# A change to a kernel

A Trainium2 kernel in Tile for eight cores. Each change is traced through the code before it is run; then its result is given, and at the end why.

## The inputs

From the reference program:

~~~python
kernel_name = 'mk_seq_preln_d1_jaxref_r8_98e748'
_drawn_inputs = setup_float32
def setup_float32(seed: int=0):
    np.random.seed(seed)
    _w = jnp.asarray
    def _L0_attn_setup():
        import jax, jax.numpy as jnp
        import numpy as np
        FEATS = 128
        HEAD = 16
        HEAD_DIM = FEATS // HEAD
        EPS = 1e-12
        def _l2norm(t):
            n = jnp.sqrt(jnp.sum(t * t, axis=-1, keepdims=True))
            return t / jnp.maximum(n, EPS)
        key = jax.random.key(0)
        ks = jax.random.split(key, 10)
        s = 0.02
        inp = {'x': jax.random.normal(ks[0], (4, 256, FEATS), dtype=jnp.float32), 'Wq': jax.random.normal(ks[1], (FEATS, FEATS), dtype=jnp.float32) * s, 'bq': jnp.zeros((FEATS,), dtype=jnp.float32), 'Wk': jax.random.normal(ks[2], (FEATS, FEATS), dtype=jnp.float32) * s, 'bk': jnp.zeros((FEATS,), dtype=jnp.float32), 'Wv': jax.random.normal(ks[3], (FEATS, FEATS), dtype=jnp.float32) * s, 'bv': jnp.zeros((FEATS,), dtype=jnp.float32), 'Wo': jax.random.normal(ks[4], (FEATS, FEATS), dtype=jnp.float32) * s, 'bo': jnp.zeros((FEATS,), dtype=jnp.float32), 'm': jnp.full((HEAD,), 0.5, dtype=jnp.float32)}
        return inp
    _L0_attn_in = _L0_attn_setup()
    def _L0_ffn_setup():
        import jax, jax.numpy as jnp
        import numpy as np
        B, S, H, E, K = (4, 256, 128, 8, 2)
        F = 4 * H
        key = jax.random.key(0)
        ks = jax.random.split(key, 6)
        s_h = 1.0 / np.sqrt(H)
        s_f = 1.0 / np.sqrt(F)
        return {'x': jax.random.normal(ks[0], (B, S, H), dtype=jnp.float32), 'Wg': jax.random.uniform(ks[1], (E, H), minval=-s_h, maxval=s_h, dtype=jnp.float32), 'w1': jax.random.uniform(ks[2], (E, H, F), minval=-s_h, maxval=s_h, dtype=jnp.float32), 'b1': jax.random.uniform(ks[3], (E, F), minval=-s_h, maxval=s_h, dtype=jnp.float32), 'w2': jax.random.uniform(ks[4], (E, F, H), minval=-s_f, maxval=s_f, dtype=jnp.float32), 'b2': jax.random.uniform(ks[5], (E, H), minval=-s_f, maxval=s_f, dtype=jnp.float32)}
    _L0_ffn_in = _L0_ffn_setup()
    _d = {'L0_attn_x': _L0_attn_in['x'], 'L0_attn_Wq': _L0_attn_in['Wq'], 'L0_attn_bq': _L0_attn_in['bq'], 'L0_attn_Wk': _L0_attn_in['Wk'], 'L0_attn_bk': _L0_attn_in['bk'], 'L0_attn_Wv': _L0_attn_in['Wv'], 'L0_attn_bv': _L0_attn_in['bv'], 'L0_attn_Wo': _L0_attn_in['Wo'], 'L0_attn_bo': _L0_attn_in['bo'], 'L0_attn_m': _L0_attn_in['m'], 'L0_ffn_Wg': _L0_ffn_in['Wg'], 'L0_ffn_w1': _L0_ffn_in['w1'], 'L0_ffn_b1': _L0_ffn_in['b1'], 'L0_ffn_w2': _L0_ffn_in['w2'], 'L0_ffn_b2': _L0_ffn_in['b2']}
    _x0 = _d['L0_attn_x']
    _d['L0_attn_x'] = jax.random.normal(jax.random.fold_in(jax.random.key(0), 1), (16, 256, 128), dtype=_x0.dtype)
    del _x0
    return _d
def setup_float32(seed=0):
    import zlib
    import numpy as np
    out = dict(_drawn_inputs(seed))
    spreads = {'L0_attn_bq': (0.0, 0.597),
     'L0_attn_bk': (0.0, 0.298),
     'L0_attn_bv': (0.0, 0.297),
     'L0_attn_bo': (0.0, 0.1),
     'L0_attn_m': (0.5, 0.6)}
    factors = {'L0_attn_Wk': 3.393, 'L0_attn_Wv': 3.557, 'L0_ffn_b1': 8.0, 'L0_ffn_b2': 6.768}
    for name, (base, spread) in spreads.items():
        noise = np.random.default_rng([zlib.crc32(name.encode()), seed]).standard_normal(out[name].shape)
        drawn = base * np.exp(spread * noise) if base else spread * noise
        out[name] = jnp.asarray(drawn.astype(out[name].dtype))
    for name, factor in factors.items():
        out[name] = (out[name] * factor).astype(out[name].dtype)
    return out
def setup_inputs():
    return {k: jnp.asarray(v).astype(jnp.bfloat16) for k, v in setup_float32(0).items()}
~~~

## The kernel

This version passes the check below.

~~~python
import concourse.bass as bass
import concourse.tile as tile
from concourse import mybir
from concourse.libnrt import PhysicalAddress, get_dma_mask_from_physical, logical_to_physical_core_id
F32 = mybir.dt.float32
BF = mybir.dt.bfloat16
ALU = mybir.AluOpType
ACTF = mybir.ActivationFunctionType
AX = mybir.AxisListType
ENG = mybir.EngineType
def input_shard_spec():
    return {"L0_attn_x": (("core_a", "core_b", "hbm"), None, None)}
def kernel(tc: tile.TileContext, ins: dict, outs: list) -> None:
    nc = tc.nc
    ins = {k: v[:] for k, v in ins.items()}
    out = outs[0][:]
    x = ins["L0_attn_x"]
    E, C = 8, 4
    ctx = []
    def pool(name, **kw):
        p = tc.tile_pool(name=name, **kw)
        ctx.append(p)
        return p.__enter__()
    cst = pool("cst", bufs=1)
    wk = pool("wk", bufs=2)
    gp = pool("gp", bufs=3)
    ps = pool("ps", bufs=2, space=bass.MemoryType.PSUM)
    ev_a = cst.tile([128, 7, 256], BF, name="ev_a")
    ev_b = cst.tile([64, 2, 7, 256], BF, name="ev_b")
    ov_a = out.rearrange("(r b) (p j) f -> b p r (j f)", r=8, j=2)[0]
    ov_b = out.rearrange("(r b) (j p t) f -> b j p r (t f)", r=8, j=2, t=2)[1]
    xt = cst.tile([128, 2, 2, 128], BF, name="xt")
    wkqv = cst.tile([128, 3, 128], BF, name="wkqv")
    bkqv = cst.tile([128, 3, 128], BF, name="bkqv")
    wo2 = cst.tile([128, 2, 128], BF, name="wo2")
    bo_bc = cst.tile([128, 128], BF, name="bo_bc")
    bo_col = cst.tile([128, 1], BF, name="bo_col")
    mcol = cst.tile([128, 1], BF, name="mcol")
    wg = cst.tile([8, 128], BF, name="wg")
    b2r = cst.tile([128, 128], BF, name="b2r")
    w1 = cst.tile([128, 8, 512], BF, name="w1")
    w1c = cst.tile([128, 8, 512], BF, name="w1c")
    w1p = cst.tile([128, 8, 512], BF, name="w1p")
    w2 = cst.tile([128, 8, 4, 128], BF, name="w2")
    nc.vector.memset(b2r[:], 0.0)
    w1v = ins["L0_ffn_w1"].rearrange("e h f -> h e f")
    w2v = ins["L0_ffn_w2"].rearrange("e (p c) h -> p e c h", c=4)
    xv = [x.rearrange("b (p j) f -> b p j f", j=2)[0], x.rearrange("b (j p t) f -> b t p j f", j=2, t=2)[1]]
    def bcast(name):
        return ins["L0_attn_" + name].unsqueeze(0).to_broadcast([128, 128])
    nc.sync.dma_start(out=xt[:, 0], in_=xv[0])
    nc.scalar.dma_start(out=wkqv[:, 0, :], in_=ins["L0_attn_Wk"])
    nc.sync.dma_start(out=wkqv[:, 1, :], in_=ins["L0_attn_Wq"])
    nc.sync.dma_start(out=bkqv[:, 0, :], in_=bcast("bk"))
    nc.sync.dma_start(out=bkqv[:, 1, :], in_=bcast("bq"))
    nc.sync.dma_start(out=xt[64:128, 1], in_=xv[1][1])
    nc.sync.dma_start(out=bkqv[:, 2, :], in_=bcast("bv"))
    nc.sync.dma_start(out=bo_col[:], in_=ins["L0_attn_bo"].unsqueeze(1))
    def load_w1(a, b):
        nc.sync.dma_start(out=w1[:, a:b, :], in_=w1v[:, a:b, :])
        nc.sync.dma_start(out=w1c[:, a:b, :], in_=w1v[127:128, a:b, :].to_broadcast([128, b - a, 512]))
    load_w1(0, 1)
    nc.sync.dma_start(out=wg[:], in_=ins["L0_ffn_Wg"])
    nc.sync.dma_start(out=bo_bc[:], in_=bcast("bo"))
    load_w1(1, 2)
    nc.sync.dma_start(out=w1p[127:128, :, :], in_=ins["L0_ffn_b1"].unsqueeze(0))
    nc.sync.dma_start(out=w2[:, 0:2], in_=w2v[:, 0:2])
    load_w1(2, 4)
    load_w1(4, 6)
    nc.sync.dma_start(out=b2r[0:8, :], in_=ins["L0_ffn_b2"])
    nc.sync.dma_start(out=w2[:, 2:4], in_=w2v[:, 2:4])
    load_w1(6, 8)
    nc.sync.dma_start(out=w2[:, 4:6], in_=w2v[:, 4:6])
    nc.sync.dma_start(out=w2[:, 6:8], in_=w2v[:, 6:8])
    guard = tc.manual_schedule(engines={ENG.PE, ENG.Activation, ENG.DVE, ENG.Pool})
    guard.__enter__()
    nc.scalar.preload_act_table_set("natural_log_exp_and_others")
    ones = cst.tile([128, 256], BF, name="ones")
    nc.vector.memset(ones[:, 0:128], 1.0)
    nc.vector.memset(ones[:, 128:256], 1.0)
    nc.gpsimd.dma_start(out=wkqv[:, 2, :], in_=ins["L0_attn_Wv"])
    ident = cst.tile([128, 128], BF, name="ident")
    nc.gpsimd.affine_select(out=ident[:], in_=ones[:, 0:128], pattern=[[1, 128]], compare_op=ALU.is_equal,
                            fill=0.0, base=0, channel_multiplier=-1)
    nc.gpsimd.dma_start(out=xt[0:64, 1], in_=xv[1][0])
    nc.gpsimd.dma_start(out=mcol[:], in_=ins["L0_attn_m"].unsqueeze(1).to_broadcast([16, 8]))
    nc.gpsimd.dma_start(out=wo2[:, 1, :], in_=ins["L0_attn_Wo"])
    blk = cst.tile([128, 16, 8], BF, name="blk")
    nc.gpsimd.affine_select(out=blk[:], in_=ones[:, 0:128].rearrange("p (h d) -> p h d", d=8), pattern=[[-8, 16], [0, 8]],
                            compare_op=ALU.is_ge, fill=0.0, base=0, channel_multiplier=1)
    nc.gpsimd.affine_select(out=blk[:], in_=blk[:], pattern=[[8, 16], [0, 8]],
                            compare_op=ALU.is_ge, fill=0.0, base=7, channel_multiplier=-1)
    cen = cst.tile([128, 128], BF, name="cen")
    mean_m = cst.tile([128, 128], BF, name="mean_m")
    eps = cst.tile([128, 1], F32, name="eps")
    mhalf = cst.tile([128, 2], F32, name="mhalf")
    mone = cst.tile([128, 1], F32, name="mone")
    junk = cst.tile([128, 1], F32, name="junk")
    xT2 = [cst.tile([128, 256], BF, name=f"xT2{b}") for b in range(2)]
    smask = cst.tile([128, 128], F32, name="smask")
    wgt = cst.tile([128, 16], BF, name="wgt")
    th = cst.tile([128, 1], F32, name="th")
    sh = cst.tile([128, 1], F32, name="sh")
    wc = cst.tile([128, 3, 128], BF, name="wc")
    xbo = cst.tile([128, 2, 2, 128], F32, name="xbo")
    xbo_add = lambda b: nc.gpsimd.tensor_tensor(
        xbo[:, b], xt[:, b], bo_bc[:].unsqueeze(1).to_broadcast([128, 2, 128]), ALU.add)
    gbf = [cst.tile([128, 2, 128], BF, name=f"gbf{b}") for b in range(2)]
    def misc(shape, dt, name):
        return ps.tile(shape, dt, name=name, tag="misc", bufs=2)
    def eo(shape, dt, name):
        return ps.tile(shape, dt, name=name, tag="eo", bufs=2)
    def prep(e, eng=None):
        (eng or nc.gpsimd).tensor_tensor(w1p[0:127, e, :], w1[0:127, e, :], w1c[0:127, e, :], ALU.subtract)
    nc.vector.memset(mean_m[:], 1.0 / 128)
    nc.vector.memset(eps[:], 1e-5)
    nc.vector.memset(mhalf[:], -0.5)
    nc.vector.memset(mone[:], -1.0)
    for b in range(2):
        nc.vector.memset(xT2[b][96:128, :], 1.0)
        nc.vector.memset(gbf[b][:], 0.0)
    nc.vector.tensor_scalar(cen[:], ident[:], -1.0 / 128, None, ALU.add)
    p_warm = eo([128, 256], F32, "p_warm")
    def fill(n, w=256):
        for _ in range(n):
            nc.tensor.matmul(p_warm[:, 0:w], ones[:, 0:128], ones[:, 0:w], start=True, stop=True)
    def head_scale_a():
        nc.scalar.activation(th[:], mcol[:], ACTF.Exp, scale=-1.0)
    def head_scale_b1():
        nc.gpsimd.tensor_scalar(th[:], th[:], 1.0, 1e30, ALU.add, ALU.min)
    def head_scale_b2():
        nc.gpsimd.tensor_tensor(th[:], th[:], mone[:], ALU.pow)
    def head_scale_c():
        nc.scalar.activation(sh[:], th[:], ACTF.Exp, scale=-5.545177444479562)
    def head_scale_d():
        nc.gpsimd.tensor_scalar(smask[:], blk[:].rearrange("p h d -> p (h d)"), sh[:], None, ALU.mult)
    mean_wo = cst.tile([128, 1], F32, name="mean_wo")
    def wo_center():
        nc.vector.tensor_reduce(mean_wo[:], wo2[:, 1, :], AX.X, ALU.add)
        nc.gpsimd.tensor_scalar(mean_wo[:], mean_wo[:], 1.0 / 128, None, ALU.mult)
        nc.gpsimd.tensor_scalar(wo2[:, 0, :], wo2[:, 1, :], mean_wo[:], None, ALU.subtract)
    nid8 = cst.tile([8, 8], BF, name="nid8")
    nc.vector.tensor_scalar(nid8[:], ident[:8, :8], -1.0, None, ALU.mult)
    def gate_w_a():
        S[0]["p_wg"] = misc([128, 8], F32, "p_wg")
        nc.tensor.matmul(S[0]["p_wg"][:], wg[:], ident[:8, :8], start=True, stop=False)
        nc.tensor.matmul(S[0]["p_wg"][:], wg[:, 127:128].to_broadcast([8, 128]), nid8[:], start=False, stop=True)
    def gate_w_b():
        nc.vector.tensor_copy(wgt[:, 0:8], S[0]["p_wg"][:])
        nc.vector.tensor_tensor(wgt[:, 8:16], S[0]["p_wg"][:], wgt[:, 0:8], ALU.subtract)
    S = [dict(), dict()]
    def stats(b, j):
        if j == 0:
            S[b]["st"] = wk.tile([128, 2, 6], F32, name="st1")
        nc.vector.bn_stats(out=S[b]["st"][:, j, :], in_=xt[:, b, j, :])
    def aggr(b):
        S[b]["mv"] = wk.tile([128, 2, 2], F32, name="mv1")
        for j in range(2):
            nc.vector.bn_aggr(out=S[b]["mv"][:, j, :], in_=S[b]["st"][:, j, :])
    def tp1(b):
        S[b]["xT"] = wk.tile([128, 256], BF, name="xT")
        S[b]["p_t"] = misc([128, 256], BF, "p_t")
        for j in range(2):
            nc.tensor.transpose(S[b]["p_t"][:, j * 128 : (j + 1) * 128], xt[:, b, j, :], ident[:])
    def tp1_copy(b):
        nc.scalar.copy(S[b]["xT"][:], S[b]["p_t"][:])
    def stds(b):
        s = S[b]
        s["lnv"] = wk.tile([128, 2], F32, name="lnv")
        s["std"] = wk.tile([128, 2], F32, name="std")
        nc.scalar.activation(s["lnv"][:], s["mv"][:, :, 1], ACTF.Ln, bias=eps[:])
        nc.scalar.activation(s["std"][:], s["lnv"][:], ACTF.Exp, scale=0.5)
    def rstds(b):
        s = S[b]
        s["rstd"] = wk.tile([128, 2], F32, name="rstd")
        nc.scalar.activation(s["rstd"][:], s["lnv"][:], ACTF.Exp, scale=-0.5)
    def wc_mm(i):
        S[0]["p_wc"] = (misc if i == 1 else eo)([128, 128], F32, "p_wc")
        nc.tensor.matmul(S[0]["p_wc"][:], cen[:], wkqv[:, i, :], start=True, stop=True)
        nc.vector.tensor_copy(wc[:, i, :], S[0]["p_wc"][:])
    def wc_mm2_pe():
        S[0]["p_wc"] = eo([128, 128], F32, "p_wc")
        nc.tensor.matmul(S[0]["p_wc"][:], cen[:], wkqv[:, 2, :], start=True, stop=True)
    def wc_mm2_dve():
        nc.vector.tensor_copy(wc[:, 2, :], S[0]["p_wc"][:])
    def main_k(b):
        s = S[b]
        s["pk"] = [ps.tile([128, 512], F32, name=f"pk{j}", tag="h", bufs=4) for j in range(2)]
        main_i(b, 0)
    def main_i(b, i):
        for j in range(2):
            nc.tensor.matmul(S[b]["pk"][j][:, i * 128 : (i + 1) * 128], S[b]["xT"][:, j * 128 : (j + 1) * 128],
                             wc[:, i, :], start=(i == 0), stop=False)
    def bias_kq(b, j):
        s = S[b]
        nc.tensor.matmul(s["pk"][j][:, 0:256], s["dg"][:, j, :], bkqv[:, 0:2, :], start=False, stop=True)
    def v_mm(b):
        s = S[b]
        if b == 0:
            pv = misc([128, 2, 128], F32, "pv")
            s["pv"] = [pv[:, j, :] for j in range(2)]
        else:
            s["pv"] = [s["pk"][j][:, 256:384] for j in range(2)]
        for j in range(2):
            nc.tensor.matmul(s["pv"][j], s["xT"][:, j * 128 : (j + 1) * 128], wc[:, 2, :], start=True, stop=False)
            nc.tensor.matmul(s["pv"][j], s["dg"][:, j, :], bkqv[:, 2, :], start=False, stop=True)
    def diag(b, j):
        s = S[b]
        if j == 0:
            s["dg"] = wk.tile([128, 2, 128], BF, name="dg")
        nc.vector.tensor_scalar(s["dg"][:, j, :], ident[:], s["std"][:, j : j + 1], None, ALU.mult)
    def clamp(b):
        s = S[b]
        s["cl"] = wk.tile([128, 2], F32, name="cl")
        nc.vector.tensor_scalar(s["cl"][:], s["rstd"][:], 1e12, None, ALU.mult)
    def norm_sq(b, j):
        s = S[b]
        if j == 0:
            s["sq"] = wk.tile([128, 2, 256], F32, name="sq")
            s["ss"] = wk.tile([128, 2, 32], F32, name="ss")
        nc.scalar.activation(s["sq"][:, j, :], s["pk"][j][:, 0:256], ACTF.Square)
    def norm_red(b, j):
        s = S[b]
        nc.vector.tensor_reduce(s["ss"][:, j, :], s["sq"][:, j, :].rearrange("p (h d) -> p h d", d=8), AX.X, ALU.add)
    def norm_rs_a(b, j=slice(0, 2)):
        ss = S[b]["ss"]
        nc.scalar.activation(ss[:, j], ss[:, j], ACTF.Ln)
    def norm_rs_b(b, j=slice(0, 2)):
        ss = S[b]["ss"]
        nc.scalar.activation(ss[:, j], ss[:, j], ACTF.Exp, scale=-0.5)
    def std_b():
        s = S[1]
        s["std"] = wk.tile([128, 2], F32, name="std")
        nc.scalar.activation(s["std"][:], s["lnv"][:], ACTF.Exp, scale=0.5)
    def norm_mul(b, j):
        s = S[b]
        if j == 0:
            s["kq"] = wk.tile([128, 2, 256], BF, name="kq")
            s["kh"], s["qh"] = s["kq"][:, :, 0:128], s["kq"][:, :, 128:256]
        nc.vector.scalar_tensor_tensor(
            s["kq"][:, j, :].rearrange("p (h d) -> p h d", d=8),
            s["ss"][:, j, :].unsqueeze(2).to_broadcast([128, 32, 8]), s["cl"][:, j : j + 1],
            s["pk"][j][:, 0:256].rearrange("p (h d) -> p h d", d=8), ALU.min, ALU.mult)
    def vcopy(b, j, eng="act"):
        s = S[b]
        if "vv" not in s:
            s["vv"] = wk.tile([128, 2, 128], BF, name="vv")
        if eng == "act":
            nc.scalar.activation(s["vv"][:, j, :], s["pv"][j], ACTF.Copy, scale=s["rstd"][:, j : j + 1])
        else:
            nc.vector.tensor_scalar(s["vv"][:, j, :], s["pv"][j], s["rstd"][:, j : j + 1], None, ALU.mult)
    def q_tp(b):
        s = S[b]
        s["qT"] = wk.tile([128, 256], BF, name="qT")
        s["p_qt"] = misc([128, 256], BF, "p_qt")
        for j in range(2):
            nc.tensor.transpose(s["p_qt"][:, j * 128 : (j + 1) * 128], s["qh"][:, j, :], ident[:])
    def q_copy(b):
        if b:
            nc.vector.tensor_copy(S[b]["qT"][:], S[b]["p_qt"][:])
        else:
            nc.scalar.copy(S[b]["qT"][:], S[b]["p_qt"][:])
    def vk(b):
        s = S[b]
        s["p_vm"] = (eo if b == 0 else misc)([128, 3, 128], F32, "p_vm")
        for j in range(2):
            nc.tensor.matmul(s["p_vm"][:, 0, :], s["vv"][:, j, :], s["kh"][:, j, :], start=(j == 0), stop=(j == 1))
    def vk_mask(b):
        s = S[b]
        s["vkm"] = wk.tile([128, 128], BF, name="vkm")
        nc.vector.tensor_tensor(s["vkm"][:], s["p_vm"][:, 0, :], smask[:], ALU.mult)
    def m_a():
        s = S[0]
        mb = wk.tile([128, 2, 128], BF, name="mb")
        nc.tensor.matmul(s["p_vm"][:, 1, :], s["vkm"][:], wo2[:, 0, :], start=True, stop=True)
        nc.vector.tensor_copy(mb[:, 0, :], s["p_vm"][:, 1, :])
        s["mb"] = mb
    def m_a2():
        s = S[0]
        nc.tensor.matmul(s["p_vm"][:, 2, :], s["vkm"][:], wo2[:, 1, :], start=True, stop=True)
    def m_a3():
        nc.vector.tensor_copy(S[0]["mb"][:, 1, :], S[0]["p_vm"][:, 2, :])
    def yc_pre():
        s = S[0]
        s["p_yc"] = misc([128, 2, 128], F32, "p_yc")
        nc.tensor.matmul(s["p_yc"][:], bo_col[:].to_broadcast([128, 128]), cen[:].unsqueeze(1).to_broadcast([128, 2, 128]),
                         start=True, stop=False)
        for j in range(2):
            nc.tensor.matmul(s["p_yc"][:, j, :], s["xT"][:, j * 128 : (j + 1) * 128], cen[:], start=False, stop=False)
    def yc():
        s = S[0]
        for j in range(2):
            nc.tensor.matmul(s["p_yc"][:, j, :], s["qT"][:, j * 128 : (j + 1) * 128], s["mb"][:, 0, :],
                             start=False, stop=(j == 1))
    def ln2_sq():
        s = S[0]
        s["sqy"] = wk.tile([128, 2, 128], F32, name="sqy")
        s["ssy"] = wk.tile([128, 2], F32, name="ssy")
        for j in range(2):
            nc.scalar.activation(s["sqy"][:, j, :], s["p_yc"][:, j, :], ACTF.Square, accum_out=s["ssy"][:, j : j + 1])
    def ln2_rs():
        s = S[0]
        nc.scalar.activation(s["ssy"][:], s["ssy"][:], ACTF.Ln, scale=1.0 / 128, bias=eps[:])
        norm_rs_a(1)
        nc.scalar.activation(s["ssy"][:], s["ssy"][:], ACTF.Exp, scale=-0.5)
        norm_rs_b(1)
    def ln2_xh(j):
        s = S[0]
        if j == 0:
            s["xh"] = wk.tile([128, 2, 128], BF, name="xh2")
        nc.vector.tensor_scalar(s["xh"][:, j, :], s["p_yc"][:, j, :], s["ssy"][:, j : j + 1], None, ALU.mult)
    def ln2_tp(j):
        s = S[0]
        if j == 0:
            s["p_t2"] = [misc([128, 128], BF, f"p_t2{i}") for i in range(2)]
        nc.tensor.transpose(s["p_t2"][j][:], s["xh"][:, j, :], ident[:])
    def ln2_a2(j):
        nc.vector.tensor_copy(xT2[0][0:127, j * 128 : (j + 1) * 128], S[0]["p_t2"][j][0:127, :])
    def m_b():
        s = S[1]
        s["mb"] = wk.tile([128, 2, 128], BF, name="mb")
        nc.tensor.matmul(s["p_vm"][:, 2, :], s["vkm"][:], wo2[:, 1, :], start=True, stop=True)
    def m_b2():
        nc.vector.tensor_copy(S[1]["mb"][:, 1, :], S[1]["p_vm"][:, 2, :])
    def y_mm(b, p, stop):
        s = S[b]
        for j in range(2):
            nc.tensor.matmul(p[:, j, :], s["qT"][:, j * 128 : (j + 1) * 128], s["mb"][:, 1, :], start=True, stop=stop)
    def ln2_b0():
        S[1]["p_y"] = misc([128, 2, 128], F32, "p_y")
        y_mm(1, S[1]["p_y"], True)
    def ln2_b1a():
        s = S[1]
        s["st2"] = wk.tile([128, 2, 6], F32, name="st2")
        s["x1s"] = wk.tile([128, 2, 128], F32, name="x1s")
        nc.vector.tensor_tensor(s["x1s"][:], s["p_y"][:], xbo[:, 1], ALU.add)
    def ln2_b1b(j):
        nc.vector.bn_stats(out=S[1]["st2"][:, j, :], in_=S[1]["x1s"][:, j, :])
    def ln2_b1c():
        s = S[1]
        s["mv"] = mv = wk.tile([128, 2, 2], F32, name="mv2")
        s["rs"] = rs = wk.tile([128, 2], F32, name="rs2")
        for j in range(2):
            nc.vector.bn_aggr(out=mv[:, j, :], in_=s["st2"][:, j, :])
        nc.gpsimd.tensor_scalar(rs[:], mv[:, :, 1], 1e-5, None, ALU.add)
        nc.gpsimd.tensor_tensor(rs[:], rs[:], mhalf[:], ALU.pow)
    def ln2_b2():
        s = S[1]
        x1s, mv, rs = s["x1s"], s["mv"], s["rs"]
        xh = wk.tile([128, 2, 128], BF, name="xh2")
        for j in range(2):
            nc.vector.tensor_scalar(xh[:, j, :], x1s[:, j, :], mv[:, j, 0:1], rs[:, j : j + 1], ALU.subtract, ALU.mult)
        s["xh"] = xh
    def ln2_b3():
        S[1]["p_t2"] = misc([128, 256], BF, "p_t2")
        for j in range(2):
            nc.tensor.transpose(S[1]["p_t2"][:, j * 128 : (j + 1) * 128], S[1]["xh"][:, j, :], ident[:])
    def ln2_b4():
        nc.scalar.copy(xT2[1][0:127, :], S[1]["p_t2"][0:127, :])
    def gate_a1(b):
        p_g = misc([128, 2, 8], F32, "p_g")
        for j in range(2):
            for i in range(2):
                nc.tensor.matmul(p_g[:, j, :], xT2[b][:, j * 128 : (j + 1) * 128], wgt[:, i * 8 : (i + 1) * 8],
                                 start=(i == 0), stop=(i == 1))
        return p_g
    def gate_a2(b, p_g):
        s = S[b]
        for n in ("msk", "d", "t", "mx"):
            s[n] = wk.tile([128, 2, 8], F32, name=n)
        for j in range(2):
            nc.vector.max(out=s["mx"][:, j, :], in_=p_g[:, j, :])
    def gate_a3(b, p_g):
        s = S[b]
        mx, msk, d, t = s["mx"], s["msk"], s["d"], s["t"]
        nc.vector.tensor_tensor(d[:], p_g[:], mx[:, :, 0:1].to_broadcast([128, 2, 8]), ALU.subtract)
        nc.vector.tensor_tensor(msk[:], p_g[:], mx[:, :, 1:2].to_broadcast([128, 2, 8]), ALU.is_ge)
    def gate_a4(b):
        nc.scalar.activation(S[b]["t"][:], S[b]["d"][:], ACTF.Tanh, scale=0.5)
    def gate_b1(b):
        s = S[b]
        s["sm"] = wk.tile([128, 2], F32, name="sm")
        s["gate"] = wk.tile([128, 2, 8], F32, name="gate")
        s["gT"] = wk.tile([128, 256], BF, name="gT")
        s["ex"] = wk.tile([128, 2, 8], F32, name="ex")
        nc.vector.tensor_scalar(s["d"][:], s["t"][:], -1.0, 1.0, ALU.mult, ALU.add)
    def gate_b1r(b):
        s = S[b]
        nc.vector.reciprocal(s["d"][:], s["d"][:])
    def gate_b2(b):
        s = S[b]
        nc.vector.scalar_tensor_tensor(s["ex"][:], s["t"][:], 1.0, s["d"][:], ALU.add, ALU.mult)
    def gate_b2r(b):
        s = S[b]
        nc.vector.tensor_reduce(s["sm"][:], s["ex"][:], AX.X, ALU.add)
        nc.vector.tensor_tensor(s["d"][:], s["ex"][:], s["msk"][:], ALU.mult)
    def gate_b3r(b):
        nc.vector.reciprocal(S[b]["sm"][:], S[b]["sm"][:])
    def gate_b3(b):
        s = S[b]
        nc.vector.tensor_tensor(s["gate"][:], s["d"][:], s["sm"][:].unsqueeze(2).to_broadcast([128, 2, 8]), ALU.mult)
    def gate_b4(b):
        s = S[b]
        nc.vector.tensor_copy(gbf[b][:, :, 0:8], s["gate"][:])
    def x1_a():
        s = S[0]
        s["p_y"] = p_y = eo([128, 2, 128], F32, "p_y")
        nc.tensor.matmul(p_y[:], ident[:], xt[:, 0], start=True, stop=False)
        nc.tensor.matmul(p_y[:], mean_m[:], bo_bc[:].unsqueeze(1).to_broadcast([128, 2, 128]), start=False, stop=False)
        for j in range(2):
            nc.tensor.matmul(p_y[:, j, :], s["qT"][:, j * 128 : (j + 1) * 128], s["mb"][:, 1, :],
                             start=False, stop=(j == 1))
    def x1_a2():
        s = S[0]
        s["x1s"] = wk.tile([128, 2, 128], F32, name="x1s")
        nc.vector.tensor_copy(s["x1s"][:], s["p_y"][:])
    def gate_c(b):
        s = S[b]
        s["p_gt"] = misc([128, 256], BF, "p_gt")
        for j in range(2):
            nc.tensor.transpose(s["p_gt"][:, j * 128 : (j + 1) * 128], gbf[b][:, j, :], ident[:])
    def gate_c2(b):
        nc.vector.tensor_copy(S[b]["gT"][:], S[b]["p_gt"][:])
    def gate_d(b):
        s = S[b]
        s["p_b2"] = misc([128, 2, 128], F32, "p_b2")
        for j in range(2):
            nc.tensor.matmul(s["p_b2"][:, j, :], s["gT"][:, j * 128 : (j + 1) * 128], b2r[:], start=True, stop=True)
    def gate_d2(b):
        s = S[b]
        nc.vector.tensor_tensor(s["x1s"][:], s["p_b2"][:], s["x1s"][:], ALU.add)
    w1x = w1p[:].rearrange("h e (p c) -> h e c p", c=4)
    def up(e):
        hs = []
        for u in range(2):
            p_h = eo([128, 2, 256], F32, "p_h") if e == 1 else ps.tile([128, 2, 256], F32, name="p_h", tag="h", bufs=4)
            for c in range(2):
                nc.tensor.matmul(p_h[:, c, :], w1x[:, e, 2 * u + c, :], xT2[0][:], start=True, stop=True)
            hs.append(p_h)
        return gp.tile([128, 4, 256], BF, name="g"), hs
    def up_j(e, j, hs):
        for u in range(2):
            for c in range(2):
                nc.tensor.matmul(hs[u][:, c, j * 128 : (j + 1) * 128], w1x[:, e, 2 * u + c, :],
                                 xT2[0][:, j * 128 : (j + 1) * 128], start=True, stop=True)
    def act(gh, mid=None):
        g, hs = gh
        for u in range(2):
            nc.scalar.activation(g[:, 2 * u : 2 * u + 2, :], hs[u][:], ACTF.Gelu)
            if u == 0 and mid is not None:
                mid()
    def down_a(e, gh):
        s = S[0]
        g = gh[0]
        p_e = eo([128, 2, 128], F32, "p_e")
        s.setdefault("p_e", []).append(p_e)
        for j in range(2):
            for c in range(C):
                nc.tensor.matmul(p_e[:, j, :], g[:, c, j * 128 : (j + 1) * 128], w2[:, e, c, :],
                                 start=(c == 0), stop=(c == C - 1))
    def acc_a(e, j):
        s = S[0]
        dst = s["mine"] if e == E - 1 else s["x1s"]
        nc.vector.scalar_tensor_tensor(dst[:, j, :], s["p_e"][e][:, j, :], s["gate"][:, j, e : e + 1], s["x1s"][:, j, :],
                                       ALU.mult, ALU.add)
    def up_b(j, e):
        g = gp.tile([128, 4, 128], BF, name="gb", bufs=4)
        p_h = ps.tile([128, 4, 128], F32, name="p_h", tag="h", bufs=4)
        for c in range(C):
            nc.tensor.matmul(p_h[:, c, :], w1x[:, e, c, :], xT2[1][:, j * 128 : (j + 1) * 128], start=True, stop=True)
        nc.scalar.activation(g[:], p_h[:], ACTF.Gelu)
        return g
    def down_b(j, e, g):
        s = S[1]
        p_e = (eo if e % 2 else misc)([128, 128], F32, "p_e")
        for c in range(C):
            nc.tensor.matmul(p_e[:], g[:, c, :], w2[:, e, c, :], start=(c == 0), stop=(c == C - 1))
        dst = s["mine"] if e == E - 1 else s["x1s"]
        n = 64 if j and e >= 4 else 128
        for c in range(0, 128, n):
            nc.vector.scalar_tensor_tensor(dst[:, j, c : c + n], p_e[:, c : c + n], s["gate"][:, j, e : e + 1],
                                           s["x1s"][:, j, c : c + n], ALU.mult, ALU.add)
    def send(k, cc, sem):
        if k == 0:
            src, own = S[0]["mine"][:].rearrange("p j f -> p (j f)"), ov_a[:, 0, :]
            land, rows = ev_a[:], ov_a[:, 1:8, :]
        else:
            src = S[1]["mine"][:, k - 1, :]
            own = out.rearrange("(r b) (j p t) f -> r b j t p f", r=8, j=2, t=2)[0, 1, k - 1]
            land, rows = ev_b[:, k - 1], ov_b[k - 1, :, 1:8, :]
        for arm in tc.SwitchCoreId([ENG.Pool, ENG.SP], n=256):
            rank = arm.logical % 8
            base = arm.logical - rank
            if rank == 0:
                total = 0
                for r in range(1, 8):
                    core = logical_to_physical_core_id(base + r, arm.node_id_4, trn_type="TRN2")
                    total += bin(get_dma_mask_from_physical(core, arm.pa.phys)).count("1")
                if k:
                    total *= 2
                    for t in range(2):
                        nc.gpsimd.dma_start(out=own[t], in_=src[t * 64 : (t + 1) * 64, :])
                else:
                    nc.gpsimd.dma_start(out=own, in_=src)
                cc.wait_entry_barrier(synchronizes=[land])
                cc.wait_inc(sem, total, acquire=[land])
                nc.sync.dma_start(out=rows, in_=land)
            else:
                core = logical_to_physical_core_id(base, arm.node_id_4, trn_type="TRN2")
                pa = PhysicalAddress.from_phys(core)
                mask = get_dma_mask_from_physical(arm.pa.phys, core)
                dst = land[:, rank - 1, :]
                if k:
                    pairs = [(dst[:, t * 128 : (t + 1) * 128], src[t * 64 : (t + 1) * 64, :]) for t in range(2)]
                else:
                    pairs = [(dst, src)]
                for d, sr in pairs:
                    cc.remote_dma(d, sr, remote_sem=sem, pid=pa.pnc, routing_id=pa.rid, dma_engine_mask=mask)
    for b in range(2):
        S[b]["mine"] = cst.tile([128, 2, 128], BF, name=f"mine{b}")
    with tc.collective(replica_groups=[list(range(8))], shared_outs=[ev_a[:], ev_b[:]], sems=3) as cc:
        fill(8)
        stats(0, 0)
        stats(0, 1)
        aggr(0)
        tp1(0)
        tp1_copy(0)
        stds(0)
        rstds(0)
        head_scale_a()
        fill(1)
        wc_mm(0)
        fill(1)
        wc_mm(1)
        main_k(0)
        wc_mm2_pe()
        diag(0, 0)
        main_i(0, 1)
        diag(0, 1)
        wc_mm2_dve()
        bias_kq(0, 0)
        norm_sq(0, 0)
        bias_kq(0, 1)
        norm_sq(0, 1)
        tp1(1)
        tp1_copy(1)
        clamp(0)
        stats(1, 0)
        stats(1, 1)
        head_scale_b1()
        head_scale_b2()
        v_mm(0)
        main_k(1)
        main_i(1, 1)
        norm_red(0, 0)
        norm_rs_a(0, 0)
        norm_red(0, 1)
        head_scale_c()
        norm_rs_b(0, 0)
        norm_rs_a(0, 1)
        head_scale_d()
        wo_center()
        aggr(1)
        vcopy(0, 0)
        norm_rs_b(0, 1)
        nc.scalar.activation(S[1].setdefault("lnv", wk.tile([128, 2], F32, name="lnv"))[:], S[1]["mv"][:, :, 1],
                             ACTF.Ln, bias=eps[:])
        vcopy(0, 1)
        std_b()
        fill(5)
        rstds(1)
        norm_mul(0, 0)
        norm_mul(0, 1)
        yc_pre()
        vk(0)
        q_tp(0)
        nc.vector.tensor_copy(junk[:], smask[:, 0:1])
        diag(1, 0)
        vk_mask(0)
        diag(1, 1)
        q_copy(0)
        bias_kq(1, 0)
        norm_sq(1, 0)
        m_a()
        bias_kq(1, 1)
        norm_sq(1, 1)
        yc()
        m_a2()
        v_mm(1)
        norm_red(1, 0)
        norm_red(1, 1)
        ln2_sq()
        ln2_rs()
        m_a3()
        prep(0)
        prep(1)
        xbo_add(1)
        for e in range(2, E - 2):
            prep(e)
        nc.scalar.preload_act_table_set("gelu_and_others")
        gate_w_a()
        fill(2)
        x1_a()
        fill(2)
        clamp(1)
        gate_w_b()
        ln2_xh(0)
        ln2_xh(1)
        hs = [ps.tile([128, 2, 256], F32, name="p_h", tag="h", bufs=4) for u in range(2)]
        gs = [(gp.tile([128, 4, 256], BF, name="g"), hs)]
        for j in range(2):
            ln2_tp(j)
            ln2_a2(j)
        for j in range(2):
            up_j(0, j, hs)
        vcopy(1, 1)
        norm_mul(1, 0)
        vcopy(1, 0)
        p_g = gate_a1(0)
        x1_a2()
        norm_mul(1, 1)
        act(gs[0])
        gs.append(up(1))
        gs.append(up(2))
        vk(1)
        q_tp(1)
        gate_a2(0, p_g)
        gate_a3(0, p_g)
        gate_a4(0)
        act(gs[1])
        vk_mask(1)
        gate_b1(0)
        gate_b1r(0)
        q_copy(1)
        gate_b2(0)
        gate_b2r(0)
        gate_b3r(0)
        half = [(j, e) for j in range(2) for e in range(E)]
        hs = []
        for i in range(E):
            if 1 < i < E - 2:
                gs.append(up(i + 2))
            if i == 0:
                gs.append(up(3))
                m_b()
                m_b2()
                gate_b3(0)
                gate_b4(0)
            if i == 2:
                gate_c(0)
                gate_c2(0)
            if i == 4:
                gate_d(0)
                ln2_b3()
            if i == 5:
                p_g = gate_a1(1)
                gate_a2(1, p_g)
            if i == 6:
                hs += [up_b(*half[0]), up_b(*half[1])]
            if i == 7:
                hs += [up_b(*half[2]), up_b(*half[3])]
            down_a(i, gs[i])
            if i + 2 < E:
                act(gs[i + 2], {4: ln2_b4}.get(i))
            if i == 0:
                ln2_b0()
                ln2_b1a()
                ln2_b1b(0)
                ln2_b1b(1)
                acc_a(0, 0)
                ln2_b1c()
                acc_a(0, 1)
                prep(E - 2)
                prep(E - 1)
            if i == 3:
                ln2_b2()
            if i in (1, 2, 3, 4):
                acc_a(i, 0)
                acc_a(i, 1)
            if i == 4:
                gate_d2(0)
            if i == 5:
                acc_a(5, 0)
                gate_a3(1, p_g)
                gate_a4(1)
                acc_a(5, 1)
            if i == 6:
                gate_b1(1)
                gate_b1r(1)
                acc_a(6, 0)
                gate_b2(1)
                acc_a(6, 1)
                gate_b2r(1)
                gate_b3r(1)
                gate_b3(1)
                gate_b4(1)
            if i == 7:
                acc_a(7, 0)
                acc_a(7, 1)
        send(0, cc, cc.sems[0])
        for i, (j, e) in enumerate(half):
            if i == 4:
                gate_c(1)
                gate_c2(1)
            if i == 6:
                gate_d(1)
            down_b(j, e, hs[i])
            if i + 4 < len(half):
                hs.append(up_b(*half[i + 4]))
            if i == 6:
                gate_d2(1)
            if e == E - 1:
                send(1 + j, cc, cc.sems[1 + j])
    guard.__exit__(None, None, None)
    for p in reversed(ctx):
        p.__exit__(None, None, None)
~~~

## The check

Each version is built for the chip and then run in the instruction-level simulator with its race detector on. The run must end, and the outputs must be finite and agree with the reference within bounds. A version can fail by a data race, a semaphore race, a deadlock, NaN or inf, wrong values, a read of memory that it has not written, or a refusal by the build. The simulator fills memory that was never written with NaN and refuses most reads of bytes that still belong to an earlier tile. Tile gives a tile its slot at its first write; tiles of one tag take their slots in the order in which the code first writes them, while other ready work may be reordered; a deadlock over slots is found when the kernel is built.

## Change 1, to the kernel above

~~~diff
--- before.py
+++ after.py
@@ -342,8 +342,7 @@
         s["rs"] = rs = wk.tile([128, 2], F32, name="rs2")
         for j in range(2):
             nc.vector.bn_aggr(out=mv[:, j, :], in_=s["st2"][:, j, :])
-        nc.gpsimd.tensor_scalar(rs[:], mv[:, :, 1], 1e-5, None, ALU.add)
-        nc.gpsimd.tensor_tensor(rs[:], rs[:], mhalf[:], ALU.pow)
+        nc.gpsimd.tensor_scalar(rs[:], mv[:, :, 1], 1e-5, -0.5, ALU.add, ALU.pow)
     def ln2_b2():
         s = S[1]
         x1s, mv, rs = s["x1s"], s["mv"], s["rs"]
@@ -648,7 +647,6 @@
                 gate_b4(0)
             if i == 2:
                 gate_c(0)
-                gate_c2(0)
             if i == 4:
                 gate_d(0)
                 ln2_b3()
@@ -663,15 +661,18 @@
             if i + 2 < E:
                 act(gs[i + 2], {4: ln2_b4}.get(i))
             if i == 0:
+                acc_a(0, 0)
+                acc_a(0, 1)
+                prep(E - 2)
+            if i == 1:
                 ln2_b0()
                 ln2_b1a()
+            if i == 2:
                 ln2_b1b(0)
                 ln2_b1b(1)
-                acc_a(0, 0)
                 ln2_b1c()
-                acc_a(0, 1)
-                prep(E - 2)
                 prep(E - 1)
+                gate_c2(0)
             if i == 3:
                 ln2_b2()
             if i in (1, 2, 3, 4):
~~~

### Trace

1. The diff, hunk by hunk.
   - `ln2_b1c`: two Pool instructions on `rs` become one `tensor_scalar` with ADD 1e-5, then POW -0.5. `mhalf` loses its reader.
   - Loop, i=2: `gate_c2(0)` leaves the place before `down_a(2)`. It touches `p_gt` (tag misc) and `gT`.
   - Loop, after `act`: `ln2_b0`/`ln2_b1a` move from i=0 to i=1; `ln2_b1b`/`ln2_b1c`, `prep(7)` and `gate_c2(0)` go to i=2; `prep(6)` stays at i=0. These touch misc `p_y`, wk `st2`, `x1s`, `mv2`, `rs2`, and `w1p[:,6..7]`.

2. Is the new Pool instruction legal? Its input `mv[:, :, 1]` is SBUF F32 [128,2], the input the old add read. The output is SBUF F32 [128,2]. Two immediates on a Pool `tensor_scalar` already appear in `tensor_scalar(th[:], th[:], 1.0, 1e30, ALU.add, ALU.min)`, and POW on Pool appears in `tensor_tensor(th[:], th[:], mone[:], ALU.pow)`. No PSUM operand is involved. POW as the second op of a Pool `tensor_scalar` is not printed elsewhere, and the Trainium skill does not say whether it is accepted. This remains a small open risk.

3. Does its value change? The old form computed (var+1e-5)^(-0.5) through an F32 store; the new one computes the same expression. Variance is nonnegative, so the base is at least about 1e-5 and the result is finite. `mhalf` is still written by its memset and merely goes unread. The old in-place Pool chain disappears and leaves no wait behind: `ln2_b2` reads `rs`, and Tile orders it after the Pool write.

4. Names before reads. `p_y`: `ln2_b0` at i=1, read by `ln2_b1a` directly after. `st2` and `x1s` are made in `ln2_b1a` (i=1), used by `ln2_b1b` at i=2. `mv` and `rs` are set at i=2, read by `ln2_b2` at i=3. `xh` from i=3 feeds `ln2_b3` at i=4. The inputs of `ln2_b0` are `qT` from `q_copy(1)` before the loop and `mb` from `m_b2` at i=0. Every producer precedes its reader in code order.

5. Can the misc tag (two slots) block? First writes run: `p_g`, `p_vm`(1), `p_qt`(1), `p_y` (i=1), `p_gt` (i=2), `p_b2` (i=4), `p_t2` (i=4), `p_g`(1) (i=5). That sequence is the old one.
   - `p_qt` needs `p_g` free: `gate_a3(0)` reads it on DVE, which waits on no later PE work.
   - `p_y` and `p_gt` need `p_vm` and `p_qt` gone: `m_b2` at i=0 and `q_copy(1)` before the loop end them.
   - `p_b2` and `p_t2` need `p_y` and `p_gt` gone: `ln2_b1a` (i=1) and the moved `gate_c2` (i=2) end them, both ahead of i=4 on DVE.
   - `p_g`(1) needs one of `p_b2`, `p_t2`: `gate_d2(0)` and `ln2_b4` both stand in i=4.

6. Could moved DVE work hold up PE in a circle? At i=1 PE runs `down_a(1)`, then `ln2_b0`; DVE runs `ln2_b1a`, then `acc_a(1)`. `down_a(1)` needs an eo slot, released by `x1_a2` or `acc_a(0)`, both earlier on DVE. At i=2 PE runs `up(4)`, `gate_c`, `down_a(2)`; DVE then runs `ln2_b1b`, the aggregations, `gate_c2` and `acc_a(2)`. `down_a(2)` wants the slot ended by `acc_a(0)`, while `gate_c` wants `gbf` from `gate_b4` at i=0. At i=4 `gate_d` waits for `gate_c2`, and `ln2_b3` for `ln2_b2` from i=3. No cycle appears.

7. Pool and the expert weights. Order is `prep(6)` at i=0, then the `rs` instruction and `prep(7)` at i=2. `prep(6)` needs only the `load_w1(6, 8)` DMAs. Readers: `up(i+2)` reaches 6 at i=4 and 7 at i=5, both after the writes. `up_b` starts at i=6 with experts 0 and 1.

8. Accumulation order: `acc_a(0)` needs `gate` from `gate_b3(0)` earlier in i=0 and S[0]'s `x1s` from `x1_a2` before the loop. The S[1] `x1s` is the second tile of a two-slot tag. `gate_d2(0)` at i=4 still adds before `acc_a(7)` copies into `mine`. No sum loses a term, and the sends are untouched.

9. Weighing: the moves keep tag order and every producer ahead of its reader. The riskiest new access is the late `gate_c2(0)`, whose `gT` is read by `gate_d(0)` only at i=4; the `if i == 4` line closes it. What remains is the Pool ADD/POW form at the build. The forecast is a pass, with refusal as the alternative.

Verdict before the run: it passes the check (chance of passing: 85 in 100).

### Result

The version was refused by the build.

~~~text
AssertionError: tensor_scalar on nc.gpsimd: op0=add and op1=pow must each be one of bypass, add, subtract, mult, max, min, is_equal, is_gt, is_ge, is_le, is_lt, the Pool engine's TENSOR_SCALAR op set (neuron-cc: NCC_IXCG966 "Instruction engine check failed (Pool)"; a bit-vector op pair is a Vector-engine-only form there, NCC_IBIR766). not_equal and the bit-vector ops run on nc.vector.tensor_scalar; divide, pow, mod and abs_max on neither engine's tensor_scalar
~~~

## Trying a fix

Step 2 left this open: `ln2_b1c` now gives `nc.gpsimd.tensor_scalar` op0=add and op1=pow, and pow is outside the printed set on either engine. The repair can take the power through `tensor_tensor` with `mhalf`, the form already used on `th`. No other `tensor_scalar` names pow.

~~~diff
--- before.py
+++ after.py
@@ -343,5 +343,6 @@
         for j in range(2):
             nc.vector.bn_aggr(out=mv[:, j, :], in_=s["st2"][:, j, :])
-        nc.gpsimd.tensor_scalar(rs[:], mv[:, :, 1], 1e-5, -0.5, ALU.add, ALU.pow)
+        nc.gpsimd.tensor_scalar(rs[:], mv[:, :, 1], 1e-5, None, ALU.add)
+        nc.gpsimd.tensor_tensor(rs[:], rs[:], mhalf[:], ALU.pow)
     def ln2_b2():
         s = S[1]
~~~

Both instructions stood in the passing kernel, and `mhalf` is still written by its memset, so the build accepts them. The moves stay: `p_y` at i=1, the statistics, `prep(7)` and `gate_c2(0)` at i=2. Their misc order is unchanged, and `m_b2` and `q_copy(1)` free the slots that `p_y` and `p_gt` need. Pool reaches `prep(7)` before `up(7)` at i=5. The refusal could have hidden a fault in the moves, but none shows. Chance of passing: 93 in 100.

The patched version passed the check.

The run confirms that the refusal is gone and that the moved calls pass together with the two restored instructions; no move was tested alone, and the patched version was not run on a chip. The patch cures the fault for the check and adds no order beyond that of the two instructions the kernel had before. It gives up the fusion into one Pool instruction, and the code shows no other place to mend.

## Why change 1 failed

Each op of a `tensor_scalar` must be in the op set of that instruction on its engine; the build's message states this rule. Before the change, the Pool `tensor_scalar` in `ln2_b1c` held ADD alone, and the power stood in a `tensor_tensor` that read its exponent from `mhalf`, the form that `head_scale_b2` uses with `mone`. Restoring that pair removes the refused op pair and gives `mhalf` its reader again.

On a chip. The build refuses this version, so no program exists and nothing reaches a chip.

The trace in hindsight. Step 2 went wrong. It argued from "POW on Pool appears in `tensor_tensor(th[:], th[:], mone[:], ALU.pow)`" and took legality in one instruction kind as near-evidence for another. It did say that POW as second op of a Pool `tensor_scalar` is printed nowhere else, yet filed this as "a small open risk", and step 9 forecast a pass.

The printed code gave a clue: every POW in the kernel is a `tensor_tensor` with a constant tile, `mone` or `mhalf`, filled just for it, while the Pool `tensor_scalar` calls use only ADD, MIN, MULT and SUBTRACT. Two memsets for constant exponents suggest that the immediate form was not available. That is a hint; the list itself stands only in the message.

Step 3's value arithmetic has no bearing on the refusal. The slot and order steps 4 to 8 concern a program that was never made; the patched version, with the same moves, passed. Step 6 names the wrong release for `down_a(1)`: between `x1_a` and `down_a(0)`, `up(1)` takes both eo slots for its two `p_h` tiles. The slot that `x1_a2` ends therefore goes to `up(1)`, and `down_a(0)` and `down_a(1)` get theirs from the two Gelus of `act(gs[1])`. Those Gelus stand before the loop on ScalarE, so the finding of no cycle is unaffected.

To carry over. When a change fuses two instructions into one, check each op against the op set of that instruction on that engine; `pow` in a Pool `tensor_tensor` says nothing about `pow` in a `tensor_scalar`. A constant tile kept only as an exponent is a sign that the immediate form may be refused.
